# A change to a kernel

A Trainium2 kernel in raw Bass. Each change is traced through the code before it is run; then its result is given, and at the end why.

## The inputs

From the reference program:

~~~python
kernel_name = 'mk_seq_preln_d1_jaxref_r8_30cbd6'
_drawn_inputs = setup_inputs
def setup_inputs(seed: int=0):
    np.random.seed(seed)
    _w = jnp.asarray
    def _L0_attn_setup():
        import jax, jax.numpy as jnp
        import numpy as np
        DIM = 128
        B, N = (8, 512)
        EPS = 1e-06
        key = jax.random.key(seed)
        k1, k2, k3, k4 = jax.random.split(key, 4)
        x = jax.random.normal(k1, (B, N, DIM), dtype=jnp.float32)
        s = 1.0 / np.sqrt(DIM)
        W_qkv = jax.random.uniform(k2, (3 * DIM, DIM), jnp.float32, -s, s)
        W_out = jax.random.uniform(k3, (DIM, DIM), jnp.float32, -s, s)
        b_out = jax.random.uniform(k4, (DIM,), jnp.float32, -s, s)
        return {'x': x, 'W_qkv': W_qkv, 'W_out': W_out, 'b_out': b_out}
    _L0_attn_in = _L0_attn_setup()
    def _L0_ffn_setup():
        import math
        import jax, jax.numpy as jnp
        from jax import lax
        import numpy as np
        E = 16
        K = 2
        CF = 1.25
        key = jax.random.key(seed)
        k0, k1, k2, k3, k4 = jax.random.split(key, 5)
        B, S, D, H = (2, 256, 128, 128)
        scale = 0.02
        return {'x': jax.random.normal(k0, (B, S, D), dtype=jnp.float32), 'router_w': jax.random.normal(k1, (D, E), dtype=jnp.float32) * scale, 'gate_w': jax.random.normal(k2, (E, D, H), dtype=jnp.float32) * scale, 'up_w': jax.random.normal(k3, (E, D, H), dtype=jnp.float32) * scale, 'down_w': jax.random.normal(k4, (E, H, D), dtype=jnp.float32) * scale}
    _L0_ffn_in = _L0_ffn_setup()
    _d = {'L0_attn_x': _L0_attn_in['x'], 'L0_attn_W_qkv': _L0_attn_in['W_qkv'], 'L0_attn_W_out': _L0_attn_in['W_out'], 'L0_attn_b_out': _L0_attn_in['b_out'], 'L0_ffn_router_w': _L0_ffn_in['router_w'], 'L0_ffn_gate_w': _L0_ffn_in['gate_w'], 'L0_ffn_up_w': _L0_ffn_in['up_w'], 'L0_ffn_down_w': _L0_ffn_in['down_w']}
    _x0 = _d['L0_attn_x']
    _d['L0_attn_x'] = jax.random.normal(jax.random.fold_in(jax.random.key(seed), 1), (16, 256, 128), dtype=_x0.dtype)
    del _x0
    return _d
def setup_inputs(seed=0):
    import zlib
    import numpy as np
    out = dict(_drawn_inputs(seed))
    spreads = {}
    factors = {'L0_ffn_router_w': 8.0, 'L0_ffn_gate_w': 8.0, 'L0_ffn_up_w': 8.0, 'L0_ffn_down_w': 8.0}
    for name, (base, spread) in spreads.items():
        noise = np.random.default_rng([zlib.crc32(name.encode()), seed]).standard_normal(out[name].shape)
        drawn = base * np.exp(spread * noise) if base else spread * noise
        out[name] = jnp.asarray(drawn.astype(out[name].dtype))
    for name, factor in factors.items():
        out[name] = (out[name] * factor).astype(out[name].dtype)
    return out
~~~

## The kernel

This version passes the check below. Parts that the changes do not touch are left out, as marked.

~~~python
import concourse.bass as bass
from concourse import mybir
from concourse.alu_op_type import AluOpType as ALU
from contextlib import ExitStack
BLK = 128
def sizes(tokens, experts, choices):
    cap = -(-tokens * choices * 5 // (experts * 4))
    pitch = 2 * tokens
    rows = experts * pitch + BLK
    return cap, pitch, rows
def linear_attention_moe(nc, x, w_qkv, w_out, b_out, router_w, gate_w, up_w, down_w,
                         xbuf, y2, out):
# ... lines 13 to 16 left out
    P = 128
    NB, N, D = x.shape
    TB = N // P
    NT = NB * TB
    E = router_w.shape[1]
    K = 2
    NTOK = NB * N
# ... lines 24 to 26 left out
    W = D + 2
# ... lines 28 to 35 left out
    U = 8
    PAIRS = U // 2
    FIRSTS = E // U
    STATIC = K * NTOK // BLK // U
    MINTURNS = STATIC + 1
# ... lines 41 to 44 left out
    XR, YR, WR = 8, 16, 8
    HALF = NT // 2
    CHUNKS = (0, 1, 4, 10, 16)
    GROUPS = (0, 1, 4, 7, 10, 13, 16)
    with ExitStack() as ctx:
        def sb(name, shape, dt=F32):
            return ctx.enter_context(nc.sbuf_tensor(name, shape, dt))
        def sem(name):
            return ctx.enter_context(nc.semaphore(name))
        banks = [ctx.enter_context(nc.psum_tensor(f"bank{i}", [P, 512], F32)) for i in range(8)]
# ... lines 55 to 62 left out
        ew_sb = sb("ew_sb", [P, E + 1, 3 * D])
        zeros = sb("zeros", [P, D])
        ident = sb("ident", [P, P])
        tri_f = sb("tri_f", [P, P])
        before = sb("before", [P, P], BF16)
        pick = sb("pick", [P, NB, NB], BF16)
        ones_bf = sb("ones_bf", [P, P], BF16)
        ln_eps = sb("ln_eps", [P, 1])
        warm = sb("warm", [P, 1])
        tok_i = sb("tok_i", [P, NT], I32)
        part_i = sb("part_i", [P, 1], I32)
        place1 = sb("place1", [P, 1])
        iota_i = sb("iota_i", [P, E], I32)
        iota_e = sb("iota_e", [P, E])
        base_i = sb("base_i", [P, TB, E], I32)
        base_bf = sb("base_bf", [P, TB, E], BF16)
        base_e = sb("base_e", [P, E])
        step_i = sb("step_i", [P, LEV], I32)
        step_f = sb("step_f", [P, LEV])
        rowc_i = sb("rowc_i", [P, NL], I32)
        rowc = sb("rowc", [P, NL + E])
        tailrows = sb("tailrows", [P, W])
        xs = sb("xs", [P, NT, DE])
        xa = sb("xa", [P, NT, DE])
        xf = sb("xf", [P, NT, W])
        slots = sb("slots", [P, NT * K], U32)
        oh = sb("oh", [P, NT, K, E], BF16)
        seen = sb("seen", [P, NT + 1, K, E], BF16)
        top8 = sb("top8", [P, NT, 8])
        ez = sb("ez", [P, NT, E + K])
# ... lines 93 to 99 stand in the diff
        mv1 = sb("mv1", [P, NT, 2])
        lv1 = sb("lv1", [P, NT])
        rs1 = sb("rs1", [P, NT])
        sd1 = sb("sd1", [P, NT])
        nb1 = sb("nb1", [P, NT])
        st2 = sb("st2", [P, R, TB, 6])
        mv2 = sb("mv2", [P, R, TB, 2])
        lv2 = sb("lv2", [P, R, TB])
        rs2 = sb("rs2", [P, NT])
        nb2 = sb("nb2", [P, R, TB])
        xn = sb("xn", [P, XNR, TB, D])
        xnT = sb("xnT", [P, R, N])
        ksb = sb("ksb", [P, R, TB, D])
        qsb = sb("qsb", [P, R, N])
        vsb = sb("vsb", [P, R, TB, DE + 1])
        ms = sb("ms", [P, R, DE + 1])
        den = sb("den", [P, R, TB])
        zz = sb("zz", [P, R, TB])
        tix = sb("tix", [P, R, TB, 8], U32)
        sel = sb("sel", [P, R, TB, K, E])
        tail_i = sb("tail_i", [P, E], I32)
        done = sb("done", [P, E])
        firstrow = sb("firstrow", [P, E])
        firstrow_i = sb("firstrow_i", [1, E], I32)
        whole_i = sb("whole_i", [P, E], I32)
        whole = sb("whole", [P, E])
        active = sb("active", [P, NL + E])
        ones_l = sb("ones_l", [P, NL + E])
        cum = sb("cum", [P, NL + E])
        rowv = sb("rowv", [P, NL + E])
        match = sb("match", [P, NL + E])
        rowp = sb("rowp", [P, 1])
        blocks = sb("blocks", [P, 1])
        turns_i = sb("turns_i", [P, 1], I32)
        row_i = sb("row_i", [1, P], I32)
        last = sb("last", [P, 1])
        last_i = sb("last_i", [1, NB], I32)
        eblk_i = sb("eblk_i", [P, P], I32)
        eblk = sb("eblk", [P, P])
        xe = sb("xe", [P, XR, W])
# ... lines 140 to 146 stand in the diff
        d_w, d_bias, d_ew = sem("d_w"), sem("d_bias"), sem("d_ew")
        d_x = [sem(f"d_x{i}") for i in range(4)]
        c_pool, c_dve, c_tail = sem("c_pool"), sem("c_dve"), sem("c_tail")
        c_w, c_wc = sem("c_w"), sem("c_wc")
        names = ("st1 ag1 ln1 rs1 sd1 nb1 xb xn T cT K V Q k v lx q M ms O den zz x1 st2 ag2 ln2 rs2 nb2 xf mx ix oh tag "
                 "s1 s2 rank sel slots").split()
        S = {n: sem("a_" + n) for n in names}
        d_sc_early, d_sc = sem("d_sc_early"), sem("d_sc")
        t_names = ("early_ps done firstrow firsts cnt_ps tail full left levels whole active starts cum blocks turns rowv match rowp rows_ps rows eblk tables "
                   "batch_ps in_batch last_in last last_ps lasts z zs ez esum rsum wraw rank_ps under kept wts").split()
        T = {n: sem("t_" + n) for n in t_names}
        d_tail, d_tails = sem("d_tail"), sem("d_tails")
        d_xe = [sem(f"d_xe{i}") for i in range(XR)]
        d_ye = [sem(f"d_ye{i}") for i in range(YR)]
        B = {n: sem("b_" + n) for n in "xeT_ps xeT ew dst gu_ps sg hT y_ps ye".split()}
        b_held = sem("b_held")
        b_landed = sem("b_landed")
        d_yg = [sem(f"d_yg{g}") for g in range(NB)]
        f_sum, f_out = sem("f_sum"), sem("f_out")
        d_out = sem("d_out")
        def need(eng, s, n):
            if n > 0:
                eng.wait_ge(s, n)
        block = ctx.enter_context(nc.Block())
        x_t = x.rearrange("b (t p) d -> p (b t) d", p=P)
        y2_t = y2.rearrange("(t p k) d -> p t k d", p=P, k=K)
        out_t = out.rearrange("b (t p) d -> p (b t) d", p=P)
        def at(stage, q):
            if 0 <= q < NB:
                stage(q)
        STEPS = range(0, NB + 2)
        def tiles(q):
            return slice(TB * q, TB * q + TB)
        halves = (slice(0, TB * (NB - 4)), slice(TB * (NB - 4), NT))
        def group_of(q):
            return next(c for c in range(len(GROUPS) - 1) if q < GROUPS[c + 1])
        def table_of(eng, tab, i, last):
            at = tab[0:1, U * i:U * i + U] if isinstance(i, int) else tab[0:1, bass.ds(U * i, U)]
            return nc.values_load_multi_w_load_instructions(
                at, engines=[eng.engine], min_val=0, max_val=last,
                skip_runtime_bounds_check_because="DVE makes the table from the experts' numbers and PITCH")[1]
        def later(i):
            return i - FIRSTS
        def turns_of(eng):
            eng.wait_ge(T["tables"], 1)
            return eng.value_load(turns_i[0:1, 0:1], min_val=0, max_val=FIRSTS - (-MAXN // U) - MINTURNS) + MINTURNS
        def pairs_to(eng, i, p):
            return 4 * i + p if isinstance(i, int) else eng.snap(4 * i + p)
        def slot_of(i, u, ring):
            return (U * i + u) % ring if isinstance(i, int) else u
        def landed(eng, i, u, ring, more=0):
            if isinstance(i, int):
                return 16 * ((U * i + u) // ring + more)
            return eng.snap(16 * i + 16 * (STATIC * U // ring - STATIC + more))
        def held(eng, i):
# ... lines 202 to 212 stand in the diff
        @block.sync
        def _(sp):
            for c in range(4):
                some = slice(TB * CHUNKS[c], TB * CHUNKS[c + 1])
                sp.dma_start(xs[:, some, 0:D], x_t[:, some, :]).then_inc(d_x[c], 16)
                if c == 0:
                    sp.dma_start(bias_bc[:, 0:D], b_out.rearrange("(a d) -> a d", a=1).to_broadcast([P, D])).then_inc(d_bias, 16)
            sp.dma_start(ew_sb[:, 0:E, 0:D], gate_w.rearrange("e d h -> d e h")).then_inc(d_ew, 16)
            sp.dma_start(ew_sb[:, 0:E, D:2 * D], up_w.rearrange("e d h -> d e h")).then_inc(d_ew, 16)
            sp.dma_start(ew_sb[:, 0:E, 2 * D:], down_w.rearrange("e h d -> h e d")).then_inc(d_ew, 16)
            sp.wait_ge(c_tail, 3)
            sp.dma_start(xbuf[SPARE:SPARE + BLK, :], tailrows[:, :]).then_inc(d_tail, 16)
            def load_turn(i, rows):
                for u in range(U):
                    if u % 2 == 0 and (not isinstance(i, int) or i > 0):
                        sp.wait_ge(B["xeT_ps"], pairs_to(sp, i, u // 2 + 1 - PAIRS))
                        held(sp, i)
                        sp.wait_ge(B["dst"], pairs_to(sp, i, u // 2 + 1 - PAIRS))
                        held(sp, i)
                    v = slot_of(i, u, XR)
                    sp.dma_start(xe[:, v, :], xbuf[bass.ds(rows[u], BLK), :]).then_inc(d_xe[v], 16)
            def empty_tails(part):
                some = E // (TAILTURN - FIRSTS)
                _, rows = nc.values_load_multi_w_load_instructions(
                    tail_i[0:1, some * part:some * part + some], engines=[sp.engine], min_val=0, max_val=SPARE - BLK,
                    skip_runtime_bounds_check_because="an expert keeps NTOK rows at most of its PITCH")
                for r in rows:
                    sp.dma_start(xbuf[bass.ds(r, BLK), :], tailrows[:, :]).then_inc(d_tails, 16)
            sp.wait_ge(d_tail, 16)
# ... lines 242 to 248 left out
            for i in range(FIRSTS, STATIC):
# ... lines 250 to 254 left out
            with sp.Fori(STATIC, turns_of(sp)) as i:
# ... lines 256 to 261 left out
        def _(pool):
            nc.gpsimd.memset(zeros[:, :], 0.0).then_inc(c_pool, 1)
            nc.gpsimd.memset(ident[:, :], 0.0).then_inc(c_pool, 1)
# ... lines 265 to 267 left out
            nc.gpsimd.affine_select(out=ident[:, :], in_=ident[:, :], compare_op=ALU.not_equal, fill=1.0,
# ... lines 269 to 295 left out
            def scatter_turn(i):
                for u in range(U):
                    v = slot_of(i, u, YR)
                    if u % 2 == 0:
                        pool.wait_ge(B["ye"], pairs_to(pool, i, u // 2 + 1))
                        held(pool, i)
                    nc.gpsimd.indirect_dma_start(
                        out=y2, out_offset=bass.IndirectOffsetOnAxis(ap=dst[:, v:v + 1], axis=0),
                        in_=ye[:, v, :], in_offset=None,
                        bounds_check=last_result, oob_is_err=False).then_inc(d_ye[v], 16)
            for i in range(STATIC):
                scatter_turn(i)
            turns = turns_of(pool)
            with pool.Fori(STATIC, turns) as i:
                scatter_turn(i)
        @block.scalar
        def _(act):
# ... lines 313 to 325 left out
            def cast(name, src, q, dst_ap, psum):
                act.wait_ge(S[src], q + 1)
                nc.scalar.activation(dst_ap, psum, ACT.Copy).then_inc(S[name], 1)
            def xn_of(q):
                act.wait_ge(S["nb1"], group_of(q) + 1)
                need(act, S["T"], q - XNR + 1)
# ... lines 332 to 340 left out
            def v_copy(q):
                need(act, S["M"], q - R + 1)
                cast("v", "V", q, vsb[:, q % R, :, 1:], values(q)[:, :, 0:DE])
            def x_logits(q):
                act.wait_ge(S["sd1"], group_of(q) + 1)
                for j in range(TB):
                    t = TB * q + j
                    ins = nc.scalar.activation(xs[:, t, D:], values(q)[:, j, DE:], ACT.Copy, scale=sd1[:, t:t + 1])
# ... lines 349 to 378 left out
            nc.scalar.activation(wall[:, D + 2 * D + E:], banks[6][:, 0:E], ACT.Copy).then_inc(c_wc, 1)
            nc.scalar.activation(woT[:, 0:D], banks[7][:, 2 * D:3 * D], ACT.Copy).then_inc(c_wc, 1)
            nc.scalar.activation(wall[:, 0:2 * D], banks[7][:, 0:2 * D], ACT.Copy).then_inc(c_wc, 1)
            act.wait_ge(c_w, 2)
            nc.scalar.activation(woT[:, D:], banks[6][:, E:2 * E], ACT.Copy).then_inc(c_wc, 1)
            nc.scalar.activation(bias_bc[:, D:], banks[6][:, 2 * E:3 * E], ACT.Copy).then_inc(c_wc, 1)
            xnT_copy(0)
            act.wait_ge(c_w, 3)
            nc.scalar.activation(wall[:, 2 * D:2 * D + DE], banks[5][:, 0:DE], ACT.Copy).then_inc(c_wc, 1)
            for s in STEPS:
                at(v_copy, s - 1)
                in_between(s, "v")
                if s > 0:
                    at(xnT_copy, s)
                in_between(s, "cT")
                at(x_logits, s - 1)
                in_between(s, "lx")
                at(log_of, s - 2)
                in_between(s, "ln2")
                at(deviations_of, s - 2)
                in_between(s, "rs2")
                at(m_copy, s - 1)
                in_between(s, "ms")
                at(xf_of, s - 2)
                in_between(s, "xf")
                if s == NB:
                    exponentials(0)
            exponentials(1)
            nc.scalar.activation(warm[:, :], ln_eps[:, :], ACT.Silu)
# ... lines 408 to 418 stand in the diff
                    n = landed(act, i, 2 * p + u, YR)
                    if not isinstance(i, int) or n > 0:
                        act.wait_ge(d_ye[v + u], n)
# ... lines 422 to 431 stand in the diff
            for g in range(NB):
                act.wait_ge(f_out, TB * (g + 1))
                act.dma_start(out_t[:, tiles(g), :], xa[:, tiles(g), 0:D]).then_inc(d_out, 16)
            act.wait_ge(d_out, 16 * NB)
        @block.vector
        def _(dve):
            nc.vector.memset(ln_eps[:, :], LN_EPS).then_inc(c_dve, 1)
            nc.vector.memset(ones_bf[:, :], 1.0).then_inc(c_dve, 1)
            nc.vector.memset(vsb[:, :, :, 0], 1.0).then_inc(c_dve, 1)
            nc.vector.memset(seen[:, 0, :, :], 0.0).then_inc(c_dve, 1)
            nc.vector.memset(ew_sb[:, E, :], 0.0).then_inc(c_dve, 1)
            nc.vector.memset(ones_l[:, :], 1.0).then_inc(c_dve, 1)
            dve.wait_ge(c_pool, 12)
            nc.vector.tensor_copy(before[:, :], tri_f[:, :]).then_inc(c_dve, 1)
            nc.vector.tensor_copy(iota_e[:, :], iota_i[:, :]).then_inc(c_dve, 1)
            nc.vector.tensor_copy(base_bf[:, :, :], base_i[:, :, :]).then_inc(c_dve, 1)
            nc.vector.tensor_copy(base_e[:, :], base_i[:, 0, :]).then_inc(c_dve, 1)
            nc.vector.tensor_copy(xf[:, :, TOKEN], tok_i[:, :]).then_inc(c_dve, 1)
            nc.vector.tensor_copy(place1[:, :], part_i[:, :]).then_inc(c_dve, 1)
            nc.vector.tensor_scalar(step_f[:, :], step_i[:, :], float(BLK - 1), None, ALU.add).then_inc(c_dve, 1)
            nc.vector.tensor_copy(rowc[:, 0:NL], rowc_i[:, :]).then_inc(c_dve, 1)
            nc.vector.tensor_scalar(center[:, :], ident[:, :], -1.0 / D, None, ALU.add).then_inc(c_dve, 1)
            dve.wait_ge(c_dve, 15)
            nc.vector.tensor_tensor(pick[:, :, :], iota_e[:, 0:NB].unsqueeze(1).to_broadcast([P, NB, NB]),
                                    iota_e[:, 0:NB].unsqueeze(2).to_broadcast([P, NB, NB]), ALU.is_equal).then_inc(c_dve, 1)
            def first_moments(q):
                if q in CHUNKS:
                    dve.wait_ge(d_x[CHUNKS.index(q)], 16)
                for t in range(TB * q, TB * q + TB):
# ... lines 461 to 466 left out
            def first_offsets(c):
                some = slice(TB * GROUPS[c], TB * GROUPS[c + 1])
                dve.wait_ge(S["rs1"], c + 1)
                nc.vector.scalar_tensor_tensor(out=nb1[:, some], in0=mv1[:, some, 0], scalar=-1.0, in1=rs1[:, some],
                                               op0=ALU.mult, op1=ALU.mult).then_inc(S["nb1"], 1)
# ... lines 472 to 478 left out
            def k_of(q):
                dve.wait_ge(S["K"], q + 1)
                need(dve, S["M"], q - R + 1)
                nc.vector.tensor_scalar(ksb[:, q % R, :, :], banks[1][:, 0:TB * D].rearrange("p (t d) -> p t d", t=TB), 0.0, ATT_EPS, ALU.max, ALU.add).then_inc(S["k"], 1)
            def q_of(q):
                dve.wait_ge(S["Q"], q + 1)
                need(dve, S["O"], q - R + 1)
# ... lines 486 to 494 left out
            def x1_of(q):
                dve.wait_ge(S["zz"], q + 1)
                dve.wait_ge(S["xb"], q + 1)
                for j in range(TB):
                    t = TB * q + j
                    ins = nc.vector.scalar_tensor_tensor(out=xa[:, t, :], in0=attention_sums(q)[:, j, 1:], scalar=zz[:, q % R, j:j + 1],
                                                         in1=xa[:, t, :], op0=ALU.mult, op1=ALU.add)
# ... lines 502 to 512 left out
            def nb2_of(q):
                dve.wait_ge(S["rs2"], q + 1)
                nc.vector.scalar_tensor_tensor(out=nb2[:, q % R, :], in0=mv2[:, q % R, :, 0], scalar=-1.0, in1=rs2[:, tiles(q)],
                                               op0=ALU.mult, op1=ALU.mult).then_inc(S["nb2"], 1)
# ... lines 517 to 533 left out
            def seen_first(q):
                dve.wait_ge(S["oh"], q + 1)
                need(dve, S["s2"], q)
# ... lines 537 to 541 left out
            def sel_of(q):
                dve.wait_ge(S["rank"], q + 1)
                rows = banks[7][:, 0:TB * E].rearrange("p (t e) -> p t e", t=TB)
                nc.vector.tensor_tensor(sel[:, q % R, :, :, :], rows.unsqueeze(2).to_broadcast([P, TB, K, E]), oh[:, tiles(q), :, :],
                                        ALU.mult).then_inc(S["sel"], 1)
# ... lines 547 to 551 left out
            def early_blocks():
# ... lines 553 to 555 left out
                nc.vector.tensor_tensor(firstrow[:, :], done[:, :], rowc[:, 0:E], ALU.mult).then_inc(T["firstrow"], 1)
                dve.wait_ge(T["firstrow"], 1)
                nc.vector.tensor_scalar(firstrow_i[:, :], firstrow[0:1, :], float(SPARE), None, ALU.add).then_inc(T["firsts"], 1)
            def differences(part):
# ... lines 560 to 565 left out
                nc.vector.tensor_tensor(ez[:, t, :], ez[:, t, :], rs2[:, t].unsqueeze(2).to_broadcast([P, n, E + K]),
                                        ALU.mult).then_inc(T["zs"], 1)
# ... lines 568 to 613 left out
            nc.vector.tensor_scalar(whole_i[:, :], cnt, 0.5 - BLK / 2, 1.0 / BLK, ALU.add, ALU.mult).then_inc(T["levels"], 1)
# ... lines 615 to 617 left out
            nc.vector.tensor_scalar(whole[:, :], whole_i[:, :], float(BLK), None, ALU.mult).then_inc(T["whole"], 1)
# ... lines 619 to 621 left out
            nc.vector.tensor_tensor(active[:, NL:], cnt, whole[:, :], ALU.is_gt).then_inc(T["left"], 1)
            nc.vector.tensor_tensor(rowc[:, NL:], whole[:, :], rowc[:, 0:E], ALU.add).then_inc(T["starts"], 1)
            dve.wait_ge(d_ew, 48)
            def places():
                dve.wait_ge(T["left"], 1)
                dve.wait_ge(T["active"], 1)
                nc.vector.tensor_tensor_scan(cum[:, :], ones_l[:, :], active[:, :], 0.0, ALU.mult, ALU.add).then_inc(T["cum"], 1)
                dve.wait_ge(T["starts"], 1)
                nc.vector.tensor_tensor(rowv[:, :], active[:, :], rowc[:, :], ALU.mult).then_inc(T["rowv"], 1)
                dve.wait_ge(T["cum"], 1)
                nc.vector.tensor_scalar(blocks[:, :], cum[:, NL + E - 1:], float((MINTURNS - FIRSTS) * U), None, ALU.max).then_inc(T["blocks"], 1)
            def rows_of_places():
                dve.wait_ge(T["rowv"], 1)
                nc.vector.scalar_tensor_tensor(out=match[:, :], in0=cum[:, :], scalar=place1[:, 0:1], in1=rowv[:, :],
                                               op0=ALU.is_equal, op1=ALU.mult).then_inc(T["match"], 1)
                dve.wait_ge(T["blocks"], 1)
                nc.vector.tensor_scalar(turns_i[:, :], blocks[:, :], 1.0 / U, 0.5 - 0.5 / U - MINTURNS + FIRSTS, ALU.mult,
# ... lines 639 to 641 left out
            def tables():
                dve.wait_ge(T["rows_ps"], 1)
                nc.vector.tensor_scalar(row_i[:, :], banks[7][0:1, 0:P], float(SPARE), None, ALU.add).then_inc(T["rows"], 1)
                nc.vector.tensor_scalar(eblk_i[:, :], banks[7][:, 0:P], float(SPARE), 1.0 / PITCH, ALU.add, ALU.mult).then_inc(T["eblk"], 1)
                dve.wait_ge(T["eblk"], 1)
                dve.wait_ge(T["turns"], 1)
                nc.vector.tensor_copy(eblk[:, :], eblk_i[:, :]).then_inc(T["tables"], 1)
            def weights(i, p):
                if p == 0:
                    dve.wait_ge(T["tables"], 1)
                    experts.clear()
                    experts.extend(table_of(dve, eblk_i, later(i), E))
                for u in (2 * p, 2 * p + 1):
                    v = slot_of(i, u, WR)
                    if not isinstance(i, int) or i > FIRSTS:
                        dve.wait_ge(B["y_ps"], pairs_to(dve, i, p + 1 - PAIRS))
                        held(dve, i)
                    ins = nc.vector.tensor_copy(ew[:, v, :], ew_sb[:, bass.ds(experts[u], 1), :].rearrange("p o h -> p (o h)"))
                ins.then_inc(B["ew"], 1)
            def expert_of(i, u):
                if not isinstance(i, int):
                    return eblk[:, bass.ds(U * later(i) + u, 1)]
                n = U * i + u
                return iota_e[:, n:n + 1] if i < FIRSTS else eblk[:, n - E:n - E + 1]
            def targets(i, p):
                for u in (2 * p, 2 * p + 1):
                    r, w = slot_of(i, u, XR), slot_of(i, u, YR)
                    dve.wait_ge(d_xe[r], landed(dve, i, u, XR, 1))
                    held(dve, i)
                    n = landed(dve, i, u, YR)
                    if not isinstance(i, int) or n > 0:
                        dve.wait_ge(d_ye[w], n)
                        held(dve, i)
                    ins = nc.vector.tensor_scalar(dst[:, w:w + 1], xe[:, r, FIRST:FIRST + 1], expert_of(i, u), xe[:, r, TOKEN:TOKEN + 1],
                                                  ALU.not_equal, ALU.add)
                ins.then_inc(B["dst"], 1)
# ... lines 678 to 684 stand in the diff
                dve.wait_ge(T["rowp"], 1)
                c = banks[7][0:NB, 0:E]
                nc.vector.tensor_tensor(ahead[:, 0:NL].rearrange("p (b e) -> p b e", b=LEV), c.unsqueeze(1).to_broadcast([NB, LEV, E]),
                                        step_f[0:NB, :].unsqueeze(2).to_broadcast([NB, LEV, E]), ALU.is_gt)
                nc.vector.tensor_tensor(ahead[:, NL:], c, whole[0:NB, :], ALU.is_gt).then_inc(T["in_batch"], 1)
            def last_blocks():
                ahead = match[0:NB, :]
                dve.wait_ge(T["in_batch"], 1)
                nc.vector.tensor_tensor(ahead[:, :], ahead[:, :], cum[0:NB, :], ALU.mult).then_inc(T["last_in"], 1)
                dve.wait_ge(T["last_in"], 1)
                nc.vector.tensor_reduce(last[0:NB, :], ahead[:, :], AX, ALU.max).then_inc(T["last"], 1)
            def lasts_row():
                dve.wait_ge(T["last_ps"], 1)
                nc.vector.tensor_scalar(last_i[:, :], banks[7][0:1, 0:NB], float(E), None, ALU.add).then_inc(T["lasts"], 1)
            def sums_of_choices():
                dve.wait_ge(T["ez"], 2)
                nc.vector.reduce_sum(esum[:, :], ez[:, :, 0:E], AX).then_inc(T["esum"], 1)
            def inverse_sums():
                dve.wait_ge(T["esum"], 1)
                nc.vector.reciprocal(rsum[:, :], esum[:, :]).then_inc(T["rsum"], 1)
            def raw_weights():
                dve.wait_ge(T["rsum"], 1)
                nc.vector.tensor_tensor(wraw[:, :, :], ez[:, :, E:E + K], rsum[:, :].unsqueeze(2).to_broadcast([P, NT, K]),
                                        ALU.mult).then_inc(T["wraw"], 1)
            def under_capacity(h):
                need(dve, T["kept"], h)
                dve.wait_ge(T["rank_ps"], h + 1)
                ranks = banks[6 + h][:, 0:HALF * K * E].rearrange("p (t k e) -> p t k e", t=HALF, k=K)
                nc.vector.scalar_tensor_tensor(out=under[:, :, :, :], in0=ranks, scalar=float(CAP),
                                               in1=oh[:, h * HALF:(h + 1) * HALF, :, :], op0=ALU.is_lt,
                                               op1=ALU.mult).then_inc(T["under"], 1)
            def kept_tokens(h):
                dve.wait_ge(T["under"], h + 1)
                nc.vector.reduce_sum(kept[:, h * HALF:(h + 1) * HALF, :], under[:, :, :, :], AX).then_inc(T["kept"], 1)
            def kept_weights():
                dve.wait_ge(T["wraw"], 1)
                dve.wait_ge(T["kept"], 2)
                nc.vector.tensor_tensor(wts[:, :, :], wraw[:, :, :], kept[:, :, :], ALU.mult).then_inc(T["wts"], 1)
            experts = []
            def step(now):
                if now[0] is not None:
                    if not isinstance(now[0][0], int) or now[0][0] >= FIRSTS:
                        weights(*now[0])
                    targets(*now[0])
                if now[1] is None:
                    return
                hidden(*now[1])
                if not isinstance(now[1][0], int):
                    return
                if now[1] == (0, 0):
                    places()
                if now[1] == (0, 1):
                    rows_of_places()
                if now[1] == (0, 3):
                    tables()
                if now[1] == (1, 2):
                    blocks_of_batches()
                if now[1] == (1, 3):
                    last_blocks()
                if now[1] == (2, 1):
                    lasts_row()
                if now[1] == (3, 0):
                    sums_of_choices()
                if now[1] == (3, 1):
                    inverse_sums()
                    raw_weights()
                if now[1] == (3, 2):
                    under_capacity(0)
                if now[1] == (3, 3):
                    kept_tokens(0)
                if now[1] == (4, 0):
                    under_capacity(1)
                if now[1] == (4, 1):
                    kept_tokens(1)
                if now[1] == (4, 2):
                    kept_weights()
            in_turns(dve, step)
            dve.wait_ge(T["wts"], 1)
            for g in range(NB):
                dve.wait_ge(d_yg[g], 16)
                for j in range(TB * g, TB * g + TB):
                    add_choice(0, j, f_sum)
                for j in range(TB * g, TB * g + TB):
                    dve.wait_ge(f_sum, j + 1)
                    add_choice(1, j, f_out)
        @block.tensor
        def _(pe):
            mm = nc.tensor.matmul
            pe.wait_ge(c_pool, 1)
            for _ in range(WAKE):
                mm(banks[5][:, 0:D], zeros[:, :], zeros[:, :], start=True, stop=True)
            pe.wait_ge(c_pool, 12)
            pe.wait_ge(d_w, 64)
            pe.wait_ge(c_dve, 15)
            mm(banks[6][:, 0:E], center[:, :], rw_sb[:, :], start=True, stop=True)
            nc.tensor.transpose(banks[7][:, 2 * D:3 * D], wout_sb[:, :], ident[:, :])
            nc.tensor.transpose(banks[7][:, D:2 * D], wqkv_sb[:, 1, :], ident[:, :])
            nc.tensor.transpose(banks[7][:, 0:D], wqkv_sb[:, 0, :], ident[:, :]).then_inc(c_w, 1)
            pe.wait_ge(c_wc, 1)
            mm(banks[6][:, E:2 * E], wout_sb[:, :], wall[:, 3 * D + E:], start=True, stop=True)
            mm(banks[6][:, 2 * E:3 * E], bias_col[:, 0:1].to_broadcast([P, P]), wall[:, 3 * D + E:], start=True, stop=True).then_inc(c_w, 1)
            def transposes(bank, src, name):
                for j in range(TB):
                    ins = nc.tensor.transpose(banks[bank][:, j * P:(j + 1) * P], src(j), ident[:, :])
                ins.then_inc(S[name], 1)
            def xn_transposed(q):
                pe.wait_ge(S["xn"], q + 1)
                need(pe, S["cT"], q)
                transposes(0, lambda j: xn[:, q % XNR, j, :], "T")
            def k_of(q):
                if q == 0:
                    pe.wait_ge(c_wc, 3)
                need(pe, S["k"], q)
                for j in range(TB):
                    ins = mm(banks[1][:, j * D:(j + 1) * D], xnT[:, q % R, j * P:(j + 1) * P], wall[:, D:2 * D], start=True, stop=True)
                ins.then_inc(S["K"], 1)
            def v_of(q):
                if q == 0:
                    pe.wait_ge(c_wc, 6)
                need(pe, S["v"], q)
                need(pe, S["lx"], q)
                for j in range(TB):
                    ins = mm(banks[2][:, j * VC:(j + 1) * VC], xnT[:, q % R, j * P:(j + 1) * P], wall[:, 2 * D:], start=True, stop=True)
                ins.then_inc(S["V"], 1)
            def q_of(q):
                pe.wait_ge(S["cT"], q + 1)
                need(pe, S["q"], q)
                mm(banks[3][:, 0:N], wall[:, 0:D], xnT[:, q % R, :], start=True, stop=True).then_inc(S["Q"], 1)
            def m_of(q):
                pe.wait_ge(S["k"], q + 1)
                pe.wait_ge(S["v"], q + 1)
                need(pe, S["ms"], q)
                for j in range(TB):
                    ins = mm(banks[4][:, 0:DE + 1], ksb[:, q % R, j, :], vsb[:, q % R, j, :], start=(j == 0), stop=(j == TB - 1))
                ins.then_inc(S["M"], 1)
            def o_of(q):
                pe.wait_ge(S["ms"], q + 1)
                pe.wait_ge(S["q"], q + 1)
                need(pe, S["x1"], q)
                for j in range(TB):
                    ins = mm(banks[5][:, j * (DE + 1):(j + 1) * (DE + 1)], qsb[:, q % R, j * P:(j + 1) * P], ms[:, q % R, :],
                             start=True, stop=True)
                ins.then_inc(S["O"], 1)
            def rank_of(q):
                pe.wait_ge(S["s1"], q + 1)
                need(pe, S["sel"], q)
                r = banks[7][:, 0:TB * E].rearrange("p (t e) -> p t e", t=TB)
                mm(r, ones_bf[0:1, :], base_bf[0:1, :, :], start=True, stop=False)
                for k in range(K):
                    mm(r, ones_bf[:, :], seen[:, tiles(q), k, :], start=False, stop=False)
                for k in range(K):
                    ins = mm(r, before[:, :], oh[:, tiles(q), k, :], start=False, stop=(k == K - 1))
                ins.then_inc(S["rank"], 1)
            def counts_of(q, out, name):
                pe.wait_ge(S["s2"], q)
                for k in range(K):
                    ins = mm(out, ones_bf[:, :], seen[:, TB * q, k, :], start=(k == 0), stop=(k == K - 1))
# ... lines 842 to 844 left out
            mm(banks[5][:, 0:DE], wqkv_sb[:, 2, :], woT[:, :], start=True, stop=True).then_inc(c_w, 1)
            for s in STEPS:
                if s > 0:
                    at(xn_transposed, s)
                at(m_of, s - 1)
                at(q_of, s)
                at(rank_of, s - 2)
                at(o_of, s - 1)
                at(k_of, s)
                at(v_of, s)
                if s == EARLY + 1:
                    counts_of(EARLY, banks[6][:, 0:E], "early_ps")
            pe.wait_ge(S["lx"], NB)
            counts_of(NB, banks[6][:, E:2 * E], "cnt_ps")
            pe.wait_ge(S["sel"], NB)
            pe.wait_ge(S["x1"], NB)
            pe.wait_ge(d_ew, 48)
            def rows_everywhere():
                pe.wait_ge(T["rowp"], 1)
                mm(banks[7][:, 0:P], rowp[:, 0:1].to_broadcast([P, P]), ident[:, :], start=True, stop=True).then_inc(T["rows_ps"], 1)
            def counts_by_batch():
                pe.wait_ge(c_dve, 16)
                pe.wait_ge(T["tables"], 1)
                for g in range(NB):
                    for k in range(K):
                        ins = mm(banks[7][0:NB, 0:E], pick[:, g, :], seen[:, TB * (g + 1), k, :], start=(g == 0 and k == 0),
                                 stop=(g == NB - 1 and k == K - 1))
                ins.then_inc(T["batch_ps"], 1)
            def lasts_in_a_row():
                pe.wait_ge(T["last"], 1)
                mm(banks[7][0:1, 0:NB], last[0:NB, 0:1], ident[0:NB, 0:NB], start=True, stop=True).then_inc(T["last_ps"], 1)
            def ranks_by_choice(h):
                pe.wait_ge(T["full"], 1)
                pe.wait_ge(T["left"], 1)
                pe.wait_ge(T["lasts"], 1)
                r = banks[6 + h][:, 0:HALF * K * E]
                t = slice(h * HALF, (h + 1) * HALF)
                mm(r, before[:, :], oh[:, t, :, :].rearrange("p t k e -> p (t k e)"), start=True, stop=False)
                mm(r, ones_bf[:, :], seen[:, t, :, :].rearrange("p t k e -> p (t k e)"), start=False, stop=True).then_inc(T["rank_ps"], 1)
            def transposed(i, p):
                for u in (0, 1):
                    v = slot_of(i, 2 * p + u, XR)
                    pe.wait_ge(d_xe[v], landed(pe, i, 2 * p + u, XR, 1))
                    held(pe, i)
                if not isinstance(i, int) or 4 * i + p >= 2:
                    pe.wait_ge(B["xeT"], pairs_to(pe, i, p - 1))
# ... lines 891 to 897 stand in the diff
            def gate_up(i, p):
                pe.wait_ge(B["xeT"], pairs_to(pe, i, p + 1))
                held(pe, i)
# ... lines 901 to 912 stand in the diff
            def down(i, p):
                pe.wait_ge(B["hT"], pairs_to(pe, i, p + 1))
                held(pe, i)
                if not isinstance(i, int) or 4 * i + p >= 2:
# ... lines 917 to 927 stand in the diff
                    return
                if now[0] == (0, 3):
                    rows_everywhere()
                if now[0] == (1, 2):
                    counts_by_batch()
                if now[0] == (2, 1):
                    lasts_in_a_row()
                if now[0] == (2, 2):
                    ranks_by_choice(0)
                if now[0] == (3, 0):
                    ranks_by_choice(1)
            in_turns(pe, step)
            last_static = STATIC - YR // U
            for v in range(YR):
                pe.wait_ge(d_ye[v], 16 * (last_static * U // YR))
            pe.sem_inc(b_landed, last_static * U)
            for i in range(last_static, STATIC):
                for u in range(U):
                    pe.wait_ge(d_ye[slot_of(i, u, YR)], landed(pe, i, u, YR, 1))
                    pe.sem_inc(b_landed, 1)
            with pe.Fori(STATIC, turns_of(pe)) as i:
                for u in range(U):
                    pe.wait_ge(d_ye[u], landed(pe, i, u, YR, 1))
                    pe.sem_inc(b_held, 1)
                    pe.sem_inc(b_landed, 1)
_INS = ['L0_attn_x', 'L0_attn_W_qkv', 'L0_attn_W_out', 'L0_attn_b_out', 'L0_ffn_router_w',
        'L0_ffn_gate_w', 'L0_ffn_up_w', 'L0_ffn_down_w']
def kernel(**inputs):
    import numpy as _np
    import concourse.bacc as _bacc
    from concourse import mybir as _mybir
    from concourse.bass_utils import run_bass_kernel_spmd as _run
    nc = _bacc.Bacc("TRN2", target_bir_lowering=False, num_devices=1)
    arrays, args = {}, []
    for name in _INS:
        a = _np.ascontiguousarray(inputs[name])
        arrays[f"in_{name}_dram"] = a
        args.append(nc.dram_tensor(f"in_{name}_dram", a.shape, _mybir.dt.from_np(a.dtype), kind="ExternalInput").ap())
    f32 = _mybir.dt.float32
    D = inputs['L0_attn_x'].shape[-1]
    E, K = inputs['L0_ffn_router_w'].shape[1], 2
    T = inputs['L0_attn_x'].shape[0] * inputs['L0_attn_x'].shape[1]
    _, _, rows = sizes(T, E, K)
# ... lines 971 to 976 left out
~~~

## The check

Each version is built for the chip and then run in the instruction-level simulator with its race detector on. The run must end, and the outputs must be finite and agree with the reference within bounds. A version can fail by a data race, a semaphore race, a deadlock, NaN or inf, wrong values, a read of memory that it has not written, or a refusal by the build. The simulator fills memory that was never written with NaN and refuses most reads of bytes that still belong to an earlier tile.

## Change 1, to the kernel above

~~~diff
--- before.py
+++ after.py
@@ -93,7 +93,7 @@
         esum = sb("esum", [P, NT])
         rsum = sb("rsum", [P, NT])
         wraw = sb("wraw", [P, NT, K])
-        under = sb("under", [P, HALF, K, E])
+        under = sb("under", [P, HALF, K, E], BF16)
         kept = sb("kept", [P, NT, K])
         wts = sb("wts", [P, NT, K])
         st1 = sb("st1", [P, NT, 6])
@@ -140,7 +140,7 @@
         ew = sb("ew", [P, WR, 3 * D])
         xeT = sb("xeT", [P, 2, 2 * P])
         sg = sb("sg", [P, 2, 2 * P])
-        hT = sb("hT", [P, 2, 2 * P])
+        hT = sb("hT", [P, PAIRS, 2 * P])
         ye = sb("ye", [P, YR, D])
         dst = sb("dst", [P, YR], U32)
         yg = sb("yg", [P, NT, K, D])
@@ -202,11 +202,11 @@
             if not isinstance(i, int):
                 eng.sem_inc(b_held, 1)
         def in_turns(eng, step):
-            for m in range(PAIRS * STATIC + 2):
-                step([(divmod(m - k, PAIRS) if 0 <= m - k < PAIRS * STATIC else None) for k in range(3)])
+            for m in range(PAIRS * STATIC + 3):
+                step([(divmod(m - k, PAIRS) if 0 <= m - k < PAIRS * STATIC else None) for k in range(4)])
             with eng.Fori(STATIC, turns_of(eng)) as i:
-                for m in range(PAIRS + 2):
-                    step([((i, m - k) if 0 <= m - k < PAIRS else None) for k in range(3)])
+                for m in range(PAIRS + 3):
+                    step([((i, m - k) if 0 <= m - k < PAIRS else None) for k in range(4)])
         def add_choice(k, j, signal):
             nc.vector.scalar_tensor_tensor(out=xa[:, j, 0:D], in0=yg[:, j, k, :], scalar=wts[:, j, k:k + 1], in1=xa[:, j, 0:D],
                                            op0=ALU.mult, op1=ALU.add).then_inc(signal, 1)
@@ -408,11 +408,11 @@
             def xeT_copy(i, p):
                 act.wait_ge(B["xeT_ps"], pairs_to(act, i, p + 1))
                 held(act, i)
-                nc.scalar.activation(xeT[:, p % 2, :], banks[p % 2][:, 0:2 * P], ACT.Copy).then_inc(B["xeT"], 1)
+                nc.scalar.activation(xeT[:, p % 2, :], banks[0][:, p % 2 * 2 * P:(p % 2 + 1) * 2 * P], ACT.Copy).then_inc(B["xeT"], 1)
             def silu(i, p):
                 act.wait_ge(B["gu_ps"], pairs_to(act, i, p + 1))
                 held(act, i)
-                nc.scalar.activation(sg[:, p % 2, :], banks[2 + p % 2][:, 0:2 * P], ACT.Silu).then_inc(B["sg"], 1)
+                nc.scalar.activation(sg[:, p % 2, :], banks[2 + p][:, 0:2 * P], ACT.Silu).then_inc(B["sg"], 1)
             def y_copy(i, p):
                 v = slot_of(i, 2 * p, YR)
                 for u in (0, 1):
@@ -422,10 +422,10 @@
                         held(act, i)
                 act.wait_ge(B["y_ps"], pairs_to(act, i, p + 1))
                 held(act, i)
-                nc.scalar.activation(ye[:, v:v + 2, :], banks[4 + p % 2][:, 0:2 * D].rearrange("p (b d) -> p b d", b=2),
+                nc.scalar.activation(ye[:, v:v + 2, :], banks[1][:, p % 2 * 2 * D:(p % 2 + 1) * 2 * D].rearrange("p (b d) -> p b d", b=2),
                                      ACT.Copy).then_inc(B["ye"], 1)
             def step(now):
-                for stage, pair in zip((xeT_copy, silu, y_copy), now):
+                for stage, pair in zip((xeT_copy, silu, y_copy), (now[0], now[1], now[3])):
                     if pair is not None:
                         stage(*pair)
             in_turns(act, step)
@@ -678,7 +678,7 @@
             def hidden(i, p):
                 dve.wait_ge(B["sg"], pairs_to(dve, i, p + 1))
                 held(dve, i)
-                nc.vector.tensor_tensor(hT[:, p % 2, :], sg[:, p % 2, :], banks[2 + p % 2][:, 2 * P:4 * P], ALU.mult).then_inc(B["hT"], 1)
+                nc.vector.tensor_tensor(hT[:, p, :], sg[:, p % 2, :], banks[2 + p][:, 2 * P:4 * P], ALU.mult).then_inc(B["hT"], 1)
             def blocks_of_batches():
                 ahead = match[0:NB, :]
                 dve.wait_ge(T["batch_ps"], 1)
@@ -891,7 +891,7 @@
                     held(pe, i)
                 for u in (0, 1):
                     v = slot_of(i, 2 * p + u, XR)
-                    ins = nc.tensor.transpose(banks[p % 2][:, u * P:(u + 1) * P], xe[:, v, 0:D], ident[:, :])
+                    ins = nc.tensor.transpose(banks[0][:, (2 * (p % 2) + u) * P:(2 * (p % 2) + u + 1) * P], xe[:, v, 0:D], ident[:, :])
                 ins.then_inc(B["xeT_ps"], 1)
             def weights_of(i, u):
                 return ew_sb[:, U * i + u, :] if isinstance(i, int) and i < FIRSTS else ew[:, slot_of(i, u, WR), :]
@@ -901,12 +901,12 @@
                 if not isinstance(i, int) or i >= FIRSTS:
                     pe.wait_ge(B["ew"], pairs_to(pe, i, p + 1 - PAIRS * FIRSTS))
                     held(pe, i)
-                if not isinstance(i, int) or 4 * i + p >= 2:
-                    pe.wait_ge(B["hT"], pairs_to(pe, i, p - 1))
+                if not isinstance(i, int) or i > 0:
+                    pe.wait_ge(B["hT"], pairs_to(pe, i, p + 1 - PAIRS))
                     held(pe, i)
                 for u in (0, 1):
                     for c in range(2):
-                        ins = mm(banks[2 + p % 2][:, (2 * c + u) * P:(2 * c + u + 1) * P],
+                        ins = mm(banks[2 + p][:, (2 * c + u) * P:(2 * c + u + 1) * P],
                                  weights_of(i, 2 * p + u)[:, c * D:(c + 1) * D], xeT[:, p % 2, u * P:(u + 1) * P],
                                  start=True, stop=True)
                 ins.then_inc(B["gu_ps"], 1)
@@ -917,11 +917,11 @@
                     pe.wait_ge(B["ye"], pairs_to(pe, i, p - 1))
                     held(pe, i)
                 for u in (0, 1):
-                    ins = mm(banks[4 + p % 2][:, u * D:(u + 1) * D], hT[:, p % 2, u * P:(u + 1) * P],
+                    ins = mm(banks[1][:, (2 * (p % 2) + u) * D:(2 * (p % 2) + u + 1) * D], hT[:, p, u * P:(u + 1) * P],
                              weights_of(i, 2 * p + u)[:, 2 * D:], start=True, stop=True)
                 ins.then_inc(B["y_ps"], 1)
             def step(now):
-                for stage, pair in zip((transposed, gate_up, down), now):
+                for stage, pair in zip((transposed, gate_up, down), (now[0], now[1], now[3])):
                     if pair is not None:
                         stage(*pair)
                 if now[0] is None or not isinstance(now[0][0], int):
~~~

### Trace

1. The diff, hunk by hunk.
 - `under` becomes BF16, [P, 16, 2, 16].
 - `hT` grows from 2 to `PAIRS` = 4 slots.
 - `in_turns` runs `PAIRS * STATIC + 3` steps (static) and `PAIRS + 3` (loop), with 4 entries in `now`.
 - `xeT_copy` reads a half of bank 0; `silu` reads bank 2+p; `y_copy` reads a half of bank 1. ACT's stages use now[0], now[1], now[3].
 - `hidden` writes `hT[:, p, :]` and reads bank 2+p. `sg` stays at slot p % 2.
 - `transposed` writes a half of bank 0.
 - `gate_up` waits on `B["hT"]` for `p + 1 - PAIRS` instead of `p - 1`, and writes bank 2+p.
 - `down` writes a half of bank 1 and reads `hT[:, p, :]`. PE's stages use now[0], now[1], now[3].

2. Constants. NB=16, N=256, so TB=2, NT=32, NTOK=4096, E=16. U=8, PAIRS=4, FIRSTS=2, STATIC=8192/128/8=8, HALF=16. Static pairs are numbered n = 4i+p, 0 to 31. Steps m run 0 to 34; at m=34 only now[3]=31 remains, so every pair passes every stage.

3. `under` in BF16. It holds (rank < CAP) times `oh`, which is 0 or 1, exact in BF16. `kept` is still F32, so `reduce_sum` accumulates into F32. Its output is in SBUF, so no PSUM write-dtype rule applies. It shrinks from 2048 to 1024 bytes per partition. `hT` grows from 2048 to 4096. Net growth is 1 KiB, and the full total is not formable from the printed lines. Closed.

4. Could the pipeline deadlock? PE at step m does transposed(m), gate_up(m-1), down(m-3). gate_up(n) needs hT >= n-3, which is hidden(n-4), whose gate_up was issued four steps earlier. DVE at step n does `weights` (n), waiting `B["y_ps"]` >= n-3, which is down(n-4), issued by PE at step n-1. PE before that needs only ew(n-2), made at DVE step n-2. ACT's y_copy(n) at step n+3 meets down(n) at PE step n+3; down(n) needs ye >= n-1, which is y_copy(n-2), at ACT step n+1. No cycle appears. In the loop, m goes 0 to 6, four pairs pass through each stage, and every replaced wait keeps its one `held` call per execution, so the `b_held` totals stay as they were.

5. Are the old contents of banks 4 and 5 finished before gate_up(2) and gate_up(3) write there? `pe.wait_ge(S["x1"], NB)` comes after every O, and O(q) waits `S["ms"]`. Bank 5's readers and bank 4's copy to `ms` are therefore finished. Closed by that wait.

6. `hT` with four slots. hidden(4) writes slot 0, last read by down(0). hidden(4) waits sg 5, which needs gate_up(4), issued at PE step 5, while down(0) is at step 3. The Trainium skill's TensorE page says matmuls complete in program order, so gu_ps at 5 implies down(0) has finished. Slot reuse of `hT` holds. Gate/up bank reuse: gate_up(4) waits hT >= 1, so hidden(0) has read bank 2, and silu(0) ran before it. Holds.

7. `sg` still has two slots. Is silu(2) ordered behind hidden(0)? silu(2) writes `sg[:, 0, :]`; hidden(0) reads it. silu(2) waits only `B["gu_ps"]` >= 3.
 - Before the change gate_up(2) waited `B["hT"]` >= 1, which covered hidden(0). Now `if not isinstance(i, int) or i > 0` skips the wait for n=2 entirely.
 - gate_up(2) also waits xeT >= 3, an ACT event. `B["ew"]` is skipped because i=0 < FIRSTS.
 - ACT's queue before silu(2), at step 3: copies 0 to 3, silu(0), silu(1), y_copy(0) only after silu(2) in that same step.
 - The loads in turn 0 wait for no `dst`, so the xe data does not order it.
 Nothing joins silu(2) to hidden(0). For n=6: gate_up(6) waits hT >= 3, so hidden(2) is covered but not hidden(4), the previous user of slot 0. PE's earlier down(3), at step 6, brings only hidden(3), and y_copy(3) no more. So silu(6) can overwrite slot 0 under hidden(4). From i=2 on, ew(n) follows hidden(n-2) in DVE's queue, which narrows the gap there, but turns 0 and 1 have no such wait. The suspicion becomes a write-after-read race in SBUF.

8. Bank 0, now shared by both halves. transposed(0) writes columns 0:256 and increments xeT_ps to 1. ACT copies 0:256. transposed(1) writes columns 256:512 of the same bank, and its `B["xeT"]` wait is guarded by `4 * i + p >= 2`, so it has none. PE step 0 has nothing between the two. Could `d_xe` order it? The loads of turn 0 skip the waits inside `load_turn`, so no.
 Middle trip, n=9: the wait is xeT >= 8, meaning copy(7); the copy of pair 8 may be reading columns 0:256 of bank 0 while transposed(9) writes 256:512. gate_up(7), earlier in the queue, also proves only copy(7). gate_up(8), which waits for copy(8), is issued after transposed(9). Last trip, n=31: xeT >= 30, copy(30) is open.
 The Trainium skill's PSUM page states that two engines in one bank and quadrant at once collide even at disjoint columns, and that guarding must go by bank and not by address. Before the change pairs alternated between banks 0 and 1, so the two-pair wait was enough. It no longer is.

9. Bank 1 has the same shape. down(1) at PE step 4 has no ye wait (4i+p < 2) and writes columns 256:512, while ACT's y_copy(0) may read 0:256. For n=9 the wait is ye >= 8, covering y_copy(7) and leaving y_copy(8) open. In between, gate_up(11) waits xeT >= 12, which is copy(11) at ACT step 11, queued ahead of y_copy(8) in that step; it does not cover it. Another unordered bank pair.

10. `xeT` in SBUF: copy(n) follows transposed(n), issued at step n after gate_up(n-2) at step n-1, in matmul completion order. That slot reuse is safe.

11. Weighing. The arithmetic, counts and `hT` slots hold, and no cycle is seen. Three pairs of accesses have lost their order: PE writes against ACT reads in bank 0 from the first two pairs on, the same in bank 1, and ACT's rewriting of `sg` against DVE's read. The bank 0 pair comes first, with PE free to run straight into it once its xe blocks land. All three are of the data-race class, so any wrong values would come behind the detector's report. The forecast is a data race, most likely the PSUM bank conflict or the `sg` overwrite.

Verdict before the run: it fails with a data race (chance of passing: 4 in 100).

### Result

The version failed with a data race.

~~~text
PsumBankConflict: PSUM bank conflict (core 0): Activation READ(bank0) and the earlier PE WRITE(bank0) both use PSUM bank 0, partitions 0-31, and nothing orders them: the earlier instruction is PE instruction #281 and engine Activation is only synchronized with PE instructions through #279.
Prior Instruction I-4452 :  PE Matmult out=[dt.float32@bank0_set+384:[[512, 128], [1, 128]]] in=[dt.float32@ident_set:[[128, 128], [1, 128]], dt.float32@xe_set+390:[[1040, 128], [1, 128]]] start_tensor_calc=True stop_tensor_calc=True is_transpose=True tile_size=(128, 128) tile_position=(0, 0)  update:S[b_xeT_ps]++1
Current Instruction I-1637 : ACT Activation wait:S[b_xeT_ps]>=1 out=[dt.float32@xeT_set:[[512, 128], [1, 256]]] in=[dt.float32@bank0_set:[[512, 128], [1, 256]], 0, 1, 0] func=ActivationFunctionType.Copy  update:S[b_xeT]++1
~~~

## Trying a fix

Steps 8, 9 and 7 found the faults. Activation's bank 0 read is pair 0's `xeT_copy`; PE #281, at +384, is pair 1's last transpose, beyond the synchronized #279. Banks 0 and 1 need a wait for the preceding pair's copy, since banks 6 and 7 hold rank work. `sg` needs slots whose reader is finished; `hT` has four.

~~~diff
--- before.py
+++ after.py
@@ -413,5 +413,5 @@
                 act.wait_ge(B["gu_ps"], pairs_to(act, i, p + 1))
                 held(act, i)
-                nc.scalar.activation(sg[:, p % 2, :], banks[2 + p][:, 0:2 * P], ACT.Silu).then_inc(B["sg"], 1)
+                nc.scalar.activation(hT[:, p, :], banks[2 + p][:, 0:2 * P], ACT.Silu).then_inc(B["sg"], 1)
             def y_copy(i, p):
                 v = slot_of(i, 2 * p, YR)
@@ -679,5 +679,5 @@
                 dve.wait_ge(B["sg"], pairs_to(dve, i, p + 1))
                 held(dve, i)
-                nc.vector.tensor_tensor(hT[:, p, :], sg[:, p % 2, :], banks[2 + p][:, 2 * P:4 * P], ALU.mult).then_inc(B["hT"], 1)
+                nc.vector.tensor_tensor(hT[:, p, :], hT[:, p, :], banks[2 + p][:, 2 * P:4 * P], ALU.mult).then_inc(B["hT"], 1)
             def blocks_of_batches():
                 ahead = match[0:NB, :]
@@ -887,6 +887,6 @@
                     pe.wait_ge(d_xe[v], landed(pe, i, 2 * p + u, XR, 1))
                     held(pe, i)
-                if not isinstance(i, int) or 4 * i + p >= 2:
-                    pe.wait_ge(B["xeT"], pairs_to(pe, i, p - 1))
+                if not isinstance(i, int) or 4 * i + p >= 1:
+                    pe.wait_ge(B["xeT"], pairs_to(pe, i, p))
                     held(pe, i)
                 for u in (0, 1):
@@ -914,6 +914,6 @@
                 pe.wait_ge(B["hT"], pairs_to(pe, i, p + 1))
                 held(pe, i)
-                if not isinstance(i, int) or 4 * i + p >= 2:
-                    pe.wait_ge(B["ye"], pairs_to(pe, i, p - 1))
+                if not isinstance(i, int) or 4 * i + p >= 1:
+                    pe.wait_ge(B["ye"], pairs_to(pe, i, p))
                     held(pe, i)
                 for u in (0, 1):
~~~

Each PE write to bank 0 or 1 now follows the preceding ACT read. `silu` of pair n writes the `hT` slot that `down` of n-4 read, and `gu_ps` proves that read finished; `hidden` multiplies in place. The copy awaited by `transposed(n)` belongs to ACT step n-1 and the one by `down(n)` to step n+2, so no cycle appears. No space or `held` call is added. A fault in left-out lines remains the main risk. Chance of passing: 88 in 100.

The patched version passed the check.

The pass bears out the patch as a whole, which was not run on a chip; the bank 1 and `sg` hunks were never tested alone. It cures the fault by ordering. It gives up the overlap of `transposed` and `down` with ACT's copy of the preceding pair, while the four `hT` slots, four gate banks and later `down` stay. `sg` is still allocated, though no printed line uses it now.

## Why change 1 failed

The rule stands in the message and in the Trainium skill's PSUM page: guard by bank and quadrant, not by address. Before the change `banks[p % 2]` put consecutive pairs in different banks, and the wait two pairs back covered reuse. Change 1 put both halves into bank 0 and kept that wait, so nothing orders `transposed(1)` against the copy of pair 0. That page measured ScalarE reads against TensorE writes in one bank and quadrant: error 1004 and mostly wrong data for the reader. A chip would be harmed if the two overlap; not run there.

The trace in hindsight. The forecast was right. Step 8 decided it. The bank 1 fault, which the fix also orders, was found in step 9.

Step 4 says "PE before that needs only ew(n-2)". False: PE also waits on `d_xe`, `B["xeT"]`, `B["hT"]` and `B["ye"]`. The step follows `gate_up`'s wait on `B["hT"]` and `down`'s on `B["ye"]`, but it does not follow `d_xe`, `B["xeT"]` or `down`'s own wait on `B["hT"]`, so it does not rule out a cycle through those.

Step 7 says the `ew` wait "narrows the gap". It closes it: gate_up(n) waits for ew(n), queued on DVE behind hidden(n-2), the slot's previous user, and the queue is strict FIFO. Its finding for turns 0 and 1 stands.

The message settles bank 0 only. The `sg` and bank 1 races were never reported by a run; the patched version has neither, since `silu` writes into `hT` and `down` waits for the preceding `y_copy`. Step 5 leans on the left-out `ms` copy and `attention_sums`.

To carry over. When buffers that alternated between PSUM banks are packed into column halves of one bank, recheck every wait written for the old distance of two: where the two halves lie in the same quadrants, the write must now be ordered after the other engine's access to the immediately preceding half, since disjoint columns do not separate engines.
